# A change to a kernel

A Trainium2 kernel in Tile. Each change is traced through the code before it is run; then its result is given, and at the end why.

## The inputs

From the reference program:

~~~python
kernel_name = 'mk_cond_resid_d1_seqx_r2_c37050'
_drawn_inputs = setup_inputs
def setup_inputs(seed: int=0):
    np.random.seed(seed)
    _w = jnp.asarray
    def _rec_inputs():
        import jax
        import jax.numpy as jnp
        _rk = jax.random.key(seed)
        x = 7.22e-05 + 1 * jax.random.normal(jax.random.fold_in(_rk, 1), (8, 512, 1024), jnp.float32)
        _lenS = 512 - jax.random.randint(jax.random.fold_in(_rk, 7), (8,), 0, max(1, 512 // 4) + 1, jnp.int32)
        _lenS2 = 512 - jax.random.randint(jax.random.fold_in(_rk, 8), (8,), 0, max(1, 512 // 4) + 1, jnp.int32)
        cond_2048 = jax.random.bernoulli(jax.random.fold_in(_rk, 11), 0.5063, (8, 1024)).astype(jnp.float32)
        return (x, cond_2048)
    x, cond_2048 = _rec_inputs()
    def _L0_cond_setup():
        import jax, jax.numpy as jnp
        import numpy as np
        NH = 8
        NEG = -1e+30
        key = jax.random.key(seed)
        k1, k2, k3, k4 = jax.random.split(key, 4)
        B, D, T = (4, 512, 1024)
        x = jax.random.normal(k1, (B, D, T), dtype=jnp.float32)
        mask = jax.random.randint(k2, (B, T), 0, 2).astype(jnp.float32)
        lim = float(np.sqrt(6.0 / (D + D)))
        Wq = jax.random.uniform(k3, (D, D), dtype=jnp.float32, minval=-lim, maxval=lim)
        Wo = jax.random.uniform(k4, (D, D), dtype=jnp.float32, minval=-lim, maxval=lim)
        return {'x': x, 'mask': mask, 'Wq': Wq, 'Wo': Wo}
    _L0_cond_all = _L0_cond_setup()
    _L0_cond_in = {k: v for k, v in _L0_cond_all.items() if k in ('Wq', 'Wo')}
    del _L0_cond_all
    return {'x': x, 'cond_2048': cond_2048, 'L0_cond_Wq': _L0_cond_in['Wq'], 'L0_cond_Wo': _L0_cond_in['Wo']}
def setup_inputs(seed=0):
    import zlib
    import numpy as np
    out = dict(_drawn_inputs(seed))
    spreads = {}
    factors = {}
    for name, (base, spread) in spreads.items():
        noise = np.random.default_rng([zlib.crc32(name.encode()), seed]).standard_normal(out[name].shape)
        drawn = base * np.exp(spread * noise) if base else spread * noise
        out[name] = jnp.asarray(drawn.astype(out[name].dtype))
    for name, factor in factors.items():
        out[name] = (out[name] * factor).astype(out[name].dtype)
    return out
~~~

## The kernel

This version passes the check below. Parts that the changes do not touch are left out, as marked.

~~~python
import math
from collections import defaultdict, deque
from contextlib import ExitStack
import concourse.bass as bass
import concourse.tile as tile
from concourse import mybir
from concourse.masks import make_identity
from concourse._compat import with_exitstack
F32 = mybir.dt.float32
I32 = mybir.dt.int32
BF16 = mybir.dt.bfloat16
AF = mybir.ActivationFunctionType
ALU = mybir.AluOpType
AX = mybir.AxisListType
PSUM = bass.MemoryType.PSUM
# ... lines 16 to 19 left out
Q = 32
SHORT = 544
LONG = 576
TINY = 1e-26
@with_exitstack
def attention_of_all_tokens(ctx, tc, x, mask, out, ident, wqT, woT):
    nc = tc.nc
    B, D, T = x.shape
    P = 128
    DK = D // NH
    SCALE = 1.0 / math.sqrt(DK)
    ND = D // P
    NT = T // P
# ... lines 33 to 35 left out
    A = P // Q
    sb = ctx.enter_context(tc.tile_pool(name="gsb", bufs=2))
    ps = ctx.enter_context(tc.tile_pool(name="gps", bufs=2, space=PSUM))
    dr = ctx.enter_context(tc.tile_pool(name="gdr", bufs=2, space=DRAM))
    def bank(name):
        return ps.tile([P, NB], F32, tag="t", name=name, bufs=4)
    xs, cqs, ncs, npens = {}, {}, {}, {}
    def load_batch(b):
        xs[b] = []
        for c in range(ND):
            xt = sb.tile([P, T], F32, tag="x", name=f"x_{b}_{c}", bufs=ND)
# ... lines 47 to 64 left out
    def prep_tasks(b, pr):
        nm = f"{b}_{pr}"
        qT = sb.tile([P, T], F32, tag="qT", name=f"qT_{nm}", bufs=1)
        def project(n):
            cols = slice(n * NB, (n + 1) * NB)
            pq = bank(f"pq_{nm}_{n}")
            for dc in range(ND):
                nc.tensor.matmul(
                    pq,
                    wqT[:, dc, pr * P : (pr + 1) * P],
                    xs[b][dc][:, cols],
                    start=(dc == 0),
                    stop=(dc == ND - 1),
                )
            nc.scalar.copy(qT[:, cols], pq)
            if n < NN - 1:
                return
            for h in range(2):
                rows = slice(h * DK, (h + 1) * DK)
                q2 = sb.tile([P, T], F32, tag="q2", name=f"q2_{nm}_{h}", bufs=3)
                nc.sync.dma_start(q2[0:DK, :], qT[rows, :])
                nc.sync.dma_start(q2[DK:P, 0:NB], qT[rows, NB:T])
                nc.sync.dma_start(q2[DK:P, NB:T], qT[rows, 0:NB])
                k2 = sb.tile([P, NB], F32, tag="k2", name=f"k2_{nm}_{h}", bufs=3)
                nc.gpsimd.tensor_tensor(k2, q2[:, 0:NB], ncs[b], ALU.mult)
                q2s[b, pr, h], k2s[b, pr, h] = q2, k2
# ... lines 91 to 100 left out
        if (b, pr) not in vds:
# ... lines 102 to 109 left out
    es, rs, sums, ris, tes, rbs, cTs, avs = {}, {}, {}, {}, {}, {}, {}, {}
    def scores(u):
        b, pr, h, c = u
        nm = "%d_%d_%d_%d" % u
        q2, k2 = q2s[b, pr, h], k2s[b, pr, h]
        s = ps.tile([P, T], F32, tag="s", name=f"s_{nm}")
        for r in range(2):
            at = (c * P + r * NB) % T
            nc.tensor.matmul(
                s[:, r * NB : (r + 1) * NB],
                q2[r * DK : (r + 1) * DK, at : at + P],
                k2[r * DK : (r + 1) * DK, :],
                start=True,
                stop=True,
            )
        if c == 0:
            sums[b, pr, h] = sb.tile([P, NT], F32, tag="sum", name=f"sum_{nm}")
            rs[b, pr, h] = sb.tile([P, T // Q, NT, Q], F32, tag="r", name=f"r_{nm}")
        e = sb.tile([P, T], F32, tag="e", name=f"e_{nm}", bufs=3)
        least = sb.tile([P, 1], F32, tag="least", name=f"least_{nm}", bufs=4)
        nc.vector.tensor_tensor_reduce(
            e, s, npens[b], cqs[b][:, c : c + 1], BIG, ALU.add, ALU.min, least
        )
        nc.scalar.activation(
            e, e, AF.Exp, bias=least, scale=-1.0, accum_out=sums[b, pr, h][:, c : c + 1]
        )
        es[u] = e
    def turn(u):
        b, pr, h, c = u
        nc.vector.transpose(
            rs[b, pr, h][:, :, c, :], es.pop(u).rearrange("p (b j) -> p b j", j=Q)
        )
# ... lines 142 to 144 left out
    def shares(head):
        b, pr, h = head
        nm = "%d_%d_%d" % head
        ri = ris.pop(head)
        pt = bank(f"pr_{nm}")
# ... lines 150 to 152 left out
        row = dr.tile([NT, P], F32, tag="row", name=f"row_{nm}")
# ... lines 154 to 160 left out
    def attend(head, part):
        b, pr, h = head
        nm = "%d_%d_%d" % head
# ... lines 164 to 180 left out
        rows = slice(h * DK, (h + 1) * DK)
# ... lines 182 to 208 left out
    def output(b, ec, n):
        nm = f"{b}_{ec}_{n}"
# ... lines 211 to 213 left out
        po = bank(f"po_{nm}")
# ... lines 215 to 229 left out
    with tc.manual_schedule():
# ... lines 231 to 236 left out
        last = None
        for i in range(len(heads) + 1):
            head = heads[i] if i < len(heads) else None
            before = heads[i - 1] if i else None
            if head:
                b, pr, h = head
                if h == 0:
                    nxt = order.index((b, pr)) + 1
# ... lines 245 to 249 left out
            for s in range(NT // 2):
                for c in (2 * s, 2 * s + 1):
# ... lines 252 to 257 left out
                    last = (*head, c) if head else None
# ... lines 259 to 271 left out
def attention_of_kept_tokens(ctx, tc, x, mask, wq, wo, out, ident, wqT, woT, verdict, flag):
    nc = tc.nc
    B, D, T = x.shape
    P = 128
    DK = D // NH
    SCALE = 1.0 / math.sqrt(DK)
    ND = D // P
    NT = T // P
    NB = 512
    NN = T // NB
    A = P // Q
    NQ = 4
    G16 = D // Q
    TQ = T // A
    KQ = TQ // Q
# ... lines 287 to 289 left out
    NC = -(-LONG // P)
    LAST = NC - 1
    LP = LAST * P
    W = NC * P
    assert LP < SHORT <= LP + Q and LONG == LP + DK and DK == P // 2
    NK = KH = END = 0
    sizes, places = [], []
    heads = [slice(h * DK, (h + 1) * DK) for h in range(2)]
    def fit_to(n):
        nonlocal NK, KH, END
        NK, KH, END = n, n // 2, n - LP
        assert DK % END == 0
        sizes[:] = [P] * LAST + [END]
        places[:] = [slice(END + c * P, END + (c + 1) * P) for c in range(LAST)] + [slice(0, END)]
    sb = ctx.enter_context(tc.tile_pool(name="fsb", bufs=2))
    ps = ctx.enter_context(tc.tile_pool(name="fps", bufs=2, space=PSUM))
    dr = ctx.enter_context(tc.tile_pool(name="fdr", bufs=2, space=DRAM))
    keep = ctx.enter_context(tc.tile_pool(name="keep", bufs=1))
    within = keep.tile([P, Q], F32, name="within")
    key = keep.tile([P, NC], F32, name="key")
    kept = keep.tile([P, B], F32, name="kept")
    origin = keep.tile([P, NT], I32, name="origin")
    block_origin = keep.tile([P, B, KQ], I32, name="block_origin")
    pads = keep.tile([P, B, NC], F32, name="pads")
    pens = keep.tile([P, B, NC], F32, name="pens")
    blanks = keep.tile([P, B, NC], F32, name="blanks")
    low = keep.tile([P, 2, LAST], F32, name="low")
    lowest = keep.tile([P, Q], F32, name="lowest")
    sums = [keep.tile([P, 2, NC], F32, name=f"sums_{i}") for i in range(2)]
    ris = [keep.tile([P, Q], F32, name=f"ris_{i}") for i in range(2)]
    turned = keep.tile([B * A, KQ, B * A], F32, name="turned")
    tick = keep.tile([1, 1], F32, name="tick")
    seen = {}
    ranks = dr.tile([B * A, TQ], F32, name="ranks", bufs=1)
    rows_of_x = [dr.tile([T + 1, D], F32, name=f"xd_{b}", bufs=1) for b in range(B)]
    def bank(name, tag="t"):
        return ps.tile([P, NB], F32, tag=tag, name=name, bufs=2)
    weights = {}
    xs, xbars, xins, xcs, searches = {}, {}, {}, {}, {}
    stores = [[], []]
    homes_of_x = [keep.tile([P, G16, TQ], F32, name=f"x_{i}") for i in range(XB)]
    for b in range(B):
        xs[b] = homes_of_x[b % XB]
    def by_quarter(t, a):
        return t.rearrange("(g f) (a n) -> a f g n", f=Q, a=A)[a]
    def load_half(b, r):
        cols = slice(r * TQ // 2, (r + 1) * TQ // 2)
        for a in range(A):
# ... lines 338 to 347 stand in the diff
        )
# ... lines 349 to 358 stand in the diff
        if i == 0:
            xbars[b] = sb.tile([P, G16], F32, tag="xbar", name=f"xbar_{b}")
        cols = slice(i * ND, (i + 1) * ND)
        nc.vector.tensor_reduce(xbars[b][:, cols], xs[b][:, cols, :], axis=AX.X, op=ALU.add)
    def place_ranks(b):
        if b:
            rank = sb.tile([P, T], F32, tag="rank", name=f"rank_{b}", bufs=1)
        else:
            rank = ps.tile([P, 2, NB], F32, tag="s", name="rank_0").rearrange("p r n -> p (r n)")
        found = sb.tile([P, NC], F32, tag="found", name=f"found_{b}")
        if b:
            source = sb.tile([P, NC], I32, tag="source", name=f"source_{b}")
        else:
            source = keep.tile([P, NC], I32, name="source_0")
        searches[b] = rank, found, source
    def load_ranks(b, queue=None):
        place_ranks(b)
        (queue or nc.sync).dma_start(
# ... lines 377 to 379 left out
    def search(b, i, by_sign=False):
        rank, found, source = searches[b]
        junk = sb.tile([P, T], BF16, tag="junk", name=f"junk_{b}_{i}", bufs=1)
        col = slice(i, i + 1)
        n = T - i * P
        if by_sign:
# ... lines 386 to 393 left out
            nc.vector.tensor_scalar(
                source[:, col], found[:, col], 0.5, i * P + n / 2, ALU.mult, ALU.add
            )
            return
        nc.vector.tensor_scalar(
            junk[:, :n], rank[:, i * P :], key[:, col], 0.0, ALU.is_le, ALU.add, accum_out=found[:, col]
        )
        nc.vector.tensor_scalar(source[:, col], found[:, col], float(i * P), None, ALU.add)
# ... lines 402 to 408 stand in the diff
        if i == 0:
            xins[b] = []
        xin = sb.tile([P, D], F32, tag="xin", name=f"xin_{b}_{i}", bufs=NC)
        nc.gpsimd.indirect_dma_start(
            out=xin[:n, :],
            out_offset=None,
            in_=rows_of_x[b],
            in_offset=bass.IndirectOffsetOnAxis(ap=searches[b][2][:n, i : i + 1], axis=0),
        )
        xins[b].append(xin)
    def place_tokens(b):
        if b not in xcs:
            xcs[b] = sb.tile([P, ND, NK + 1], F32, tag="xc", name=f"xc_{b}", bufs=2)
    def collect(b, i, tag="t", copy=None):
# ... lines 423 to 425 left out
        pt = bank(f"xc_{b}_{i}", tag)
        for d in range(ND):
            nc.tensor.transpose(
                pt[:, d * n : (d + 1) * n], xin[:n, d * P : (d + 1) * P], ident[:n, :n]
            )
        (copy or nc.vector.tensor_copy)(
            xcs[b][:, :, i * P : i * P + n],
            pt[:, : ND * n].rearrange("p (d n) -> p d n", d=ND),
        )
    def put_mean(b):
        place_tokens(b)
        pm = bank(f"mean_{b}")
# ... lines 438 to 441 left out
        nc.vector.tensor_scalar(xcs[b][:, :, NK], pm[:, :ND], 1.0 / T, None, ALU.mult)
    qTs, qms, vs, tops, biases, shares = {}, {}, {}, {}, {}, {}
    def project(pair, hf):
        b, pr = pair
        nm = f"{b}_{pr}"
        if hf == 0:
            qTs[pair] = sb.tile([P, W], F32, tag="qT", name=f"qT_{nm}", bufs=2)
        qT = qTs[pair]
        n = KH + hf
        pq = bank(f"pq_{nm}_{hf}")
        for d in range(ND):
            nc.tensor.matmul(
                pq[:, :n],
                wqT[:, d, pr * P : (pr + 1) * P],
                xcs[b][:, d, hf * KH : hf * KH + n],
                start=(d == 0),
                stop=(d == ND - 1),
            )
        note(nc.scalar.copy(qT[:, hf * KH : (hf + 1) * KH], pq[:, :KH]))
        if hf == 1:
            nc.scalar.copy(
                qT[:, NK:W].rearrange("p (r k) -> p r k", k=END),
                pq[:, KH - END : KH].unsqueeze(1).to_broadcast([P, (W - NK) // END, END]),
            )
            qms[pair] = sb.tile([P, 1], F32, tag="qm", name=f"qm_{nm}", bufs=4)
            nc.vector.tensor_copy(qms[pair], pq[:, KH : KH + 1])
    def turn_values(pair, last):
        nm = "%d_%d" % pair
# ... lines 470 to 473 left out
        at, n = (LAST, 1) if last else (0, LAST)
        pt = bank(f"v_{nm}_{at}")
# ... lines 476 to 483 left out
    def square(pair):
        sq = sb.tile([P, NC, P], F32, tag="sq", name="sq_%d_%d" % pair, bufs=1)
        nc.scalar.activation(sq, vs[pair], AF.Square)
        return sq
    def top_of(pair, sq):
        nm = "%d_%d" % pair
        lengths = sb.tile([P, 2 * NC], F32, tag="len", name=f"len_{nm}")
        nc.vector.tensor_reduce(
# ... lines 492 to 494 left out
            op=ALU.add,
# ... lines 496 to 498 left out
    def bias_of(pair):
        b, pr = pair
        nm = f"{b}_{pr}"
        pt = bank(f"top_{nm}")
        nc.tensor.transpose(pt[:, :P], tops.pop(pair).to_broadcast([P, P]), ident)
        m = sb.tile([P, 1], F32, tag="m", name=f"m_{nm}")
        note(nc.vector.tensor_reduce(m, pt[:, :P], axis=AX.X, op=ALU.max))
        nc.vector.tensor_scalar(m, m, -SCALE, None, ALU.mult)
        biases[pair] = sb.tile([P, NC], F32, tag="bias", name=f"bias_{nm}")
        nc.vector.tensor_scalar(biases[pair], pens[:, b, :], m, None, ALU.add)
    def blank_share(pair):
        b, pr = pair
        nm = f"{b}_{pr}"
        share = sb.tile([P, NC], F32, tag="share", name=f"share_{nm}")
        nc.scalar.activation(share, biases[pair], AF.Exp)
        nc.vector.tensor_tensor(share, share, blanks[:, b, :], ALU.mult)
        nc.vector.tensor_tensor(share, pads[:, b, :], share, ALU.subtract)
        shares[pair] = share
    es, rbs, plain, cTs, avs, begun = {}, {}, {}, {}, {}, set()
    reader = [None, None]
# ... lines 519 to 529 stand in the diff
                    for r in range(2):
                        to = slice(r * DK, (r + 1) * DK)
                        at = c * P + r * DK
                        nc.tensor.matmul(
                            s[h][to, hf, :KH],
                            qT[heads[h], at : at + DK],
                            qT[heads[h], hf * KH : (hf + 1) * KH],
# ... lines 537 to 545 stand in the diff
                    to = slice(hf * DK, (hf + 1) * DK)
                    nc.tensor.matmul(
                        s[to, h, :KH],
                        qT[heads[h], LP : LP + DK],
                        qT[heads[h], hf * KH : (hf + 1) * KH],
# ... lines 551 to 557 stand in the diff
                of[h],
                AF.Exp,
                bias=biases[pair][:, c : c + 1],
                scale=SCALE,
                accum_out=acc[:, h, c : c + 1],
            )
        es[pair, c] = e
    def weigh(pair, c, cross):
        v, e = vs[pair], es[pair, c]
        first = (pair, c) not in begun
        begun.add((pair, c))
        if c == 0 and first:
            avs[pair] = [bank("av_%d_%d_%d" % (*pair, hf), "av") for hf in range(2)]
        for r in range(2):
            rows = slice(r * DK, (r + 1) * DK)
            hf = r ^ cross
            for h in range(2):
                mm = nc.tensor.matmul(
                    avs[pair][hf][heads[h], :KH],
                    v[rows, c, heads[h]],
                    e[rows, h, hf, :] if c < LAST else e[rows, h, :],
                    start=(c == 0 and first),
                    stop=(c == LAST),
                )
                if reader[1]:
                    tc.add_manual_dep(mm.ins, reader[1], behind, reason="other row tiles' banks")
# ... lines 584 to 594 stand in the diff
        weigh(pair, c - 1, cross)
    def place_contexts(pair):
        cTs[pair] = sb.tile([P, NK], F32, tag="cT", name="cT_%d_%d" % pair, bufs=2 * ND - 1)
        return cTs[pair]
    def end_values(pair):
        cT = place_contexts(pair)
        for hf, av in enumerate(avs.pop(pair)):
            nc.scalar.copy(cT[:, hf * KH : (hf + 1) * KH], av[:, :KH])
    def end_values_last(pair):
        cT = place_contexts(pair)
        for hf, av in enumerate(avs.pop(pair)):
            cols = slice(hf * KH, (hf + 1) * KH)
            nc.vector.tensor_tensor(cT[:, cols], av[:, :KH], plain[pair][:, cols], ALU.mult)
        nc.vector.tensor_copy(cT[:, NK - 1 : NK], qms.pop(pair))
    def spread(pair, inv):
        rb = sb.tile([P, W], F32, tag="rb", name="rb_%d_%d" % pair)
        rbs[pair] = rb.rearrange("p (c a j) -> p a c j", a=A, j=Q)
        plain[pair] = rb
        for at, n in ((0, LAST), (LAST, 1)):
            pt = bank("rb_%d_%d" % (pair[1], at))
            for i in range(n):
                for h in range(2):
                    nc.tensor.matmul(
                        pt[h * DK : (h + 1) * DK, i * P : (i + 1) * P],
                        inv[:, h, at + i : at + i + 1].to_broadcast([P, DK]),
                        ident,
# ... lines 621 to 623 left out
            nc.scalar.copy(rb[:, at * P : (at + n) * P], pt[:, : n * P])
    def inverses(pair):
        b, pr = pair
        acc, ri = sums[pr % 2], ris[pr % 2]
        nc.vector.tensor_tensor(
            acc, acc, shares.pop(pair).unsqueeze(1).to_broadcast([P, 2, NC]), ALU.add
# ... lines 630 to 637 left out
        b, pr = pair
# ... lines 639 to 642 left out
        row = dr.tile([P, Q], F32, tag="row", name=f"row_{b}_{pr}")
# ... lines 644 to 649 left out
    def sum_last(pair):
        rb = rbs[pair]
        end = rb[:, 0, LAST, :]
        nc.vector.tensor_tensor(end, end, rb[:, A // 2, LAST, :], ALU.add)
# ... lines 654 to 656 left out
    def contexts(pair):
        sum_last(pair)
        cT, rb = cTs[pair], rbs.pop(pair)
        full = cT[:, :LP].rearrange("p (c a j) -> p a c j", a=A, j=Q)
        nc.vector.tensor_tensor(full, full, rb[:, :, :LAST, :], ALU.mult)
        nc.vector.tensor_tensor(cT[:, LP:], cT[:, LP:], rb[:, 0, LAST, :END], ALU.mult)
        nc.vector.tensor_copy(cT[:, NK - 1 : NK], qms.pop(pair))
    ods, gs, wholes, pos = {}, {}, {}, {}
    def place_outputs(b):
        if b not in ods:
            ods[b] = dr.tile([NK, D], F32, tag="od", name=f"od_{b}")
        return ods[b]
    def output(b, i, k, of=2):
        n = sizes[i]
        parts = P // n
        w = D // parts
        if k == 0:
            pos[b, i] = bank(f"po_{b}_{i}")
        po = pos[b, i]
        for pr in range(k * ND // of, (k + 1) * ND // of):
            for j in range(parts):
                nc.tensor.matmul(
                    po[j * n : (j + 1) * n, :w],
                    cTs[b, pr][:, i * P : i * P + n],
                    woT[:, pr, j * w : (j + 1) * w],
                    start=(pr == 0),
                    stop=(pr == ND - 1),
                )
        if k + 1 < of:
            return
# ... lines 687 to 723 stand in the diff
                block_origin[a * Q : (a + 1) * Q, :, :],
                turned.rearrange("t k (b a) -> t b k a", a=A)[:, :, :, a],
            )
        by_chunk = turned[:, :, (B - 1) * A : B * A].rearrange("t (h k) a -> t k a h", h=2)
        for k in range(A):
            nc.vector.tensor_copy(
                origin[k * Q : (k + 1) * Q, :].rearrange("t (a h) -> t a h", h=2),
                by_chunk[:, k, :, :],
            )
    def fetch(b, i, at):
        hold(at)
        g = sb.tile([P, D], F32, tag="g", name=f"g_{b}_{i}", bufs=GB)
        nc.gpsimd.indirect_dma_start(
            out=g,
            out_offset=None,
            in_=ods[b],
# ... lines 740 to 742 left out
    def finish_block(b, i):
        whole = sb.tile([P, G16, Q], F32, tag="whole", name=f"whole_{b}_{i}", bufs=2)
        nc.vector.transpose(whole, gs.pop((b, i)).rearrange("p (g f) -> p g f", f=Q))
        part = xs[b][:, :, i * Q : (i + 1) * Q]
        nc.gpsimd.tensor_tensor(part, whole, part, ALU.add)
        n = KQ // 2
        if (i + 1) % n == 0:
            cols = slice((i + 1 - n) * Q, (i + 1) * Q)
            def store():
                for a in range(A):
                    nc.sync.dma_start(
                        by_quarter(out[b], a)[:, :, cols], xs[b][a * Q : (a + 1) * Q, :, cols]
                    )
            stores[0].append(store)
    def load_last():
        xs[B] = homes_of_x[B % XB].rearrange("p (d r) n -> p d (r n)", d=ND)
        for d in range(ND):
            nc.sync.dma_start(xs[B][:, d, :], x[B - 1, d * P : (d + 1) * P, :])
    def fetch_last(b):
# ... lines 762 to 772 stand in the diff
    def finish_tokens(b, i):
        xr = xs[B][:, :, i * P : (i + 1) * P]
        pt = bank(f"o_{b}_{i}", ("t", "av")[i % 2])
        for d in range(ND):
            cols = slice(d * P, (d + 1) * P)
            nc.tensor.transpose(pt[:, cols], gs[b, i][:, cols], ident)
        nc.vector.tensor_tensor(xr, pt.rearrange("p (d t) -> p d t", d=ND), xr, ALU.add)
# ... lines 780 to 782 left out
    def issue_stores():
        for store in stores[1]:
            store()
        stores[1] = stores[0]
        stores[0] = []
    pairs = [(b, pr) for b in range(B) for pr in range(ND)]
    def load_weights(w, nm, queue=None):
        ws = []
        for e in range(ND):
            t = sb.tile([P, D], F32, tag="g", name=f"{nm}_{e}", bufs=GB)
            (queue or nc.sync).dma_start(t, w[e * P : (e + 1) * P, :])
            ws.append(t)
        return ws
    def load_wo():
        weights["wo"] = load_weights(wo, "wo")
    def turn_weights(wT, nm, d, tag="t"):
        pt = bank(f"{nm}_t{d}", tag)
        for e in range(ND):
            nc.tensor.transpose(
                pt[:, e * P : (e + 1) * P], weights[nm][e][:, d * P : (d + 1) * P], ident
            )
        nc.scalar.copy(wT[:, d, :], pt)
    def early():
# ... lines 806 to 813 stand in the diff
        upto = sb.tile([P, 3, TQ], F32, tag="e", name="upto", bufs=4)
        order = upto[:, 2, :]
        at = keep.tile([P, 2], F32, name="at")
        fold = keep.tile([P, 1], F32, name="fold")
        before = keep.tile([BA, B, A], F32, name="before")
        same = keep.tile([BA, B], F32, name="same")
# ... lines 820 to 831 left out
        count(order, [[1, TQ]], 0)
# ... lines 833 to 837 left out
        nc.gpsimd.tensor_copy(before, same.unsqueeze(2).to_broadcast([BA, B, A]))
        where(before, before, [[A, B], [1, A]], ALU.is_gt, 0, -1)
        count(key, [[P, NC]], 1)
        for ri in ris:
            nc.gpsimd.memset(ri, 1.0)
        nc.vector.tensor_scalar(at, at, fold, None, ALU.add)
# ... lines 844 to 846 left out
        spread = sb.tile([BA, 3, TQ], F32, tag="e", name="spread", bufs=4)
# ... lines 848 to 853 left out
        pt = bank("mcol_t")
# ... lines 855 to 859 left out
        nc.scalar.copy(mcol, pt[:, : 2 * BA])
        pr = bank("rank_t")
        for h in range(2):
            nc.tensor.matmul(
                pr[:BA, :TQ], mcol[:, h * BA : (h + 1) * BA], upto[:, h, :], start=(h == 0), stop=False
            )
        nc.tensor.matmul(
            pr[:BA, :TQ], before.rearrange("p b a -> p (b a)"), spread[:, 0, :], start=False, stop=True
        )
        pk = bank("kept_t", "av")
        nc.tensor.matmul(pk[:, 0:B], spread[:, 0, :P], same, start=True, stop=True)
        nc.tensor.matmul(pk[:, B : B + 1], spread[:, 1, :P], ones[:, 0:1], start=True, stop=True)
        rank = keep.tile([BA, TQ], F32, name="rank_row")
        nc.scalar.copy(rank, pr[:BA, :TQ])
# ... lines 874 to 876 left out
        for a in range(A):
            nc.tensor.matmul(
                searches[0][0][:, a * TQ : (a + 1) * TQ],
                ident[:BA, a : a + 1].to_broadcast([BA, P]),
# ... lines 881 to 886 left out
        nc.vector.tensor_scalar(most[:, 1:2], pk[:, B : B + 1], float(T), None, ALU.mult)
        nc.vector.tensor_scalar(key[DK:P, LAST:NC], key[DK:P, LAST:NC], float(-DK), None, ALU.add)
        seen["between"] = keep.tile([P, NC], F32, name="between")
        nc.vector.tensor_scalar(seen["between"], key, 0.5, None, ALU.add)
        nc.vector.tensor_reduce(most[:, 0:1], kept, axis=AX.X, op=ALU.max)
        nc.vector.tensor_tensor(most[:, 0:1], most[:, 0:1], most[:, 1:2], ALU.add)
        nc.vector.tensor_scalar(verdict, most[:, 0:1], float(2 * T), None, ALU.min)
# ... lines 894 to 910 stand in the diff
        seen["zero"] = sb.tile([1, D], F32, tag="oc", name="zero", bufs=OB)
        nc.gpsimd.memset(seen["zero"], 0.0)
        for b in range(B):
            end_rows(b)
        for b in range(B):
            nc.vector.tensor_scalar(pads[:, b, :], key, kept[:, b : b + 1], None, ALU.is_ge)
# ... lines 917 to 922 stand in the diff
        nc.vector.tensor_scalar(
            blanks[:DK, :, LAST], kept[:DK, :], -1.0, float(KH), ALU.mult, ALU.add
        )
        nc.vector.tensor_scalar(blanks[:DK, :, LAST], blanks[:DK, :, LAST], 0.0, None, ALU.max)
        nc.vector.tensor_scalar(
            blanks[DK:P, :, LAST], kept[DK:P, :], -1.0, float(NK), ALU.mult, ALU.add
        )
        nc.vector.tensor_scalar(
            blanks[DK:P, :, LAST], blanks[DK:P, :, LAST], float(KH), None, ALU.min
        )
    def place_all():
        mrow, rank = seen["mrow"], seen["rank"]
        homes = sb.tile([B * A, 2, TQ], F32, tag="oc", name="homes", bufs=OB)
        home, wrap = homes[:, 0, :], homes[:, 1, :]
        seen["home"] = home
        nc.vector.tensor_scalar(home, rank, float(-NK), None, ALU.add)
# ... lines 939 to 944 left out
        nc.vector.tensor_scalar(home, home, float(NK - 1 + END), None, ALU.add)
        nc.vector.tensor_scalar(wrap, home, float(NK), float(-NK), ALU.is_ge, ALU.mult)
        nc.vector.tensor_tensor(home, home, wrap, ALU.add)
    def turn_places():
        nc.vector.transpose(turned, seen["home"].rearrange("p (t k) -> p k t", k=KQ))
    def plan():
        todo = defaultdict(list)
        held = {}
        def put(b, pr, c, task, *args, rank=0):
            todo[b, pr, c].append((rank, task, args))
        def squares(pair):
            turn_values(pair, True)
            held[pair] = square(pair)
        def bias_and_share(pair):
            bias_of(pair)
# ... lines 960 to 966 stand in the diff
            put(b, pr, 4, lambda pair: top_of(pair, held.pop(pair)), ahead, rank=0)
            put(b, pr, 4, bias_and_share, ahead, rank=6.5)
        for n in range(1, B):
            b = n - 2
            if n == 1:
                finds = [(0, 0, 0), (0, 0, 1), (0, 0, 1), (0, 1, 2), (0, 1, 4)]
                turns = [(0, 0, 2), (0, 0, 4), (0, 1, 0), (0, 1, 1)]
                feats = [(0, 1, 2), (0, 1, 4), (0, 2, 0), (0, 2, 1)]
                takes = [(0, 1, 3), (0, 1, 3), (0, 1, 4), (0, 2, 0), (0, 2, 1)]
                mean = (0, 2, 4)
                turned = [(0, 2, 2), (0, 2, 2), (0, 2, 4), (0, 2, 4), (0, 2, 4)]
            else:
                put(b, 1, 3, load_ranks, n)
                put(b, 2, 0, load_half, n, 0)
                put(b, 3, 0, load_half, n, 1)
                finds = [(b, 3, 1), (b, 3, 2), (b, 3, 4), (b + 1, 0, 1), (b + 1, 0, 4)]
# ... lines 983 to 992 stand in the diff
                put(*feats[i], add_features, n, i, rank=8)
            for i in range(NC):
                put(*finds[i], search, n, i, rank=8)
                put(*takes[i], gather, n, i, (takes[i][:2], takes[i][2]), rank=2)
                put(*turned[i], collect, n, i, rank=6)
            put(*mean, put_mean, n, rank=5.5)
        for b in range(B - 1):
            nxt = b + 1
            if b < B - 2:
                for i in range(LAST):
                    first = (nxt, i, 4) if i == 0 else (nxt, i, 3)
                    then = (nxt, 1, 0) if i == 0 else (nxt, i, 4)
                    put(*first, output, b, i, 0, rank=6)
                    put(*then, output, b, i, 1, rank=4.5 if i == 0 else 6)
                put(nxt, 3, 2, output, b, LAST, 0, 1, rank=6)
                slots = [(0, 0), (0, 1), (0, 2), (0, 3), (0, 4), (1, 0), (1, 1), (1, 2)]
                ends = [(0, 4), (1, 0), (1, 1), (1, 2), (1, 4), (2, 0), (2, 1), (2, 2)]
                slots = [(nxt + 1, *at) for at in slots]
                ends = [(nxt + 1, *at) for at in ends]
            else:
                put(nxt, 0, 4, output, b, 0, 0, 1, rank=6)
                put(nxt, 1, 2, output, b, LAST, 0, 1, rank=6)
# ... lines 1015 to 1030 stand in the diff
        put(0, 3, 0, place_all, rank=8)
        put(0, 3, 0, turn_places, rank=8.1)
        put(0, 3, 1, place_blocks, rank=8)
        return todo
    def late(n):
        fit_to(n)
        ods.clear()
        begun.clear()
        reader[:] = None, None
        for i in range(NC):
# ... lines 1041 to 1043 left out
        nc.gpsimd.tensor_copy(xs[1][:, 0, 0:1], xins[0][LAST - 1][:, 0:1])
        for r in range(2):
            load_half(1, r)
        put_mean(0)
        for i in range(NC):
            collect(0, i, ("t", "av")[i % 2], nc.scalar.copy)
        for hf in range(2):
# ... lines 1051 to 1058 stand in the diff
        for p, pair in enumerate(pairs):
            b, pr = pair
            before = pairs[p - 1] if p else None
            final = p + 1 == len(pairs)
            for c in range(NC):
                scores(pair, c)
                weigh_behind(pair, before, c)
                if c == 0 and before:
                    end_values(before)
                    if final:
                        inv = inverses(before)
                    else:
                        invert(before)
# ... lines 1072 to 1075 left out
                if final and c == 1:
                    spread(before, inv)
                    contexts(before)
                if before and not final and c == 3 and pr and b:
                    contexts(before)
                for rank, task, args in tasks:
                    if 5 <= rank < 8:
                        task(*args)
                if before and not final and c == 3 and not (pr and b):
                    contexts(before)
                for rank, task, args in tasks:
                    if rank >= 8:
                        task(*args)
# ... lines 1089 to 1102 stand in the diff
        )
        nc.vector.tensor_reduce(worst[:, 1:2], lowest, axis=AX.X, op=ALU.min)
        nc.vector.tensor_tensor(worst[:, 0:1], worst[:, 0:1], worst[:, 1:2], ALU.min)
        pt = bank("worst_t")
        nc.tensor.transpose(pt[:1, :P], worst[:, 0:1], ident)
        one = sb.tile([1, 1], F32, tag="one", name="one")
# ... lines 1109 to 1115 stand in the diff
    return early, late
@with_exitstack
def turn_all_weights(ctx, tc, weights, ident):
    nc = tc.nc
    P, ND, D = weights[0][1].shape
    sb = ctx.enter_context(tc.tile_pool(name="wsb", bufs=2 * ND))
    ps = ctx.enter_context(tc.tile_pool(name="wps", bufs=2, space=PSUM))
    for k, (w, wT) in enumerate(weights):
        rows = []
        for e in range(ND):
            t = sb.tile([P, D], F32, tag="w", name=f"w_{k}_{e}")
            nc.sync.dma_start(t, w[e * P : (e + 1) * P, :])
            rows.append(t)
        for d in range(ND):
            pt = ps.tile([P, D], F32, tag="wt", name=f"wt_{k}_{d}")
            for e in range(ND):
                nc.tensor.transpose(
                    pt[:, e * P : (e + 1) * P], rows[e][:, d * P : (d + 1) * P], ident
                )
            nc.scalar.copy(wT[:, d, :], pt)
@with_exitstack
def kernel_body(
# ... lines 1138 to 1141 left out
    wq: bass.AP,
    wo: bass.AP,
    out: bass.AP,
):
    nc = tc.nc
    B, D, T = x.shape
    P = 128
    ND = D // P
    const = ctx.enter_context(tc.tile_pool(name="const", bufs=1))
    ident = const.tile([P, P], F32, name="ident")
    wqT = const.tile([P, ND, D], F32, name="wqT")
    woT = const.tile([P, ND, D], F32, name="woT")
# ... lines 1154 to 1171 left out
def kernel(**inputs):
# ... lines 1173 to 1179 left out
    for name in _INS:
        a = _np.ascontiguousarray(inputs[name])
        arrays[f"in_{name}_dram"] = a
        args.append(nc.dram_tensor(f"in_{name}_dram", a.shape, _mybir.dt.from_np(a.dtype), kind="ExternalInput").ap())
    for i, (shape, dtype) in enumerate(_OUTS):
        dt = _mybir.dt.from_np(_np.dtype(dtype))
        args.append(nc.dram_tensor(f"out_{i}_dram", shape, dt, kind="ExternalOutput").ap())
# ... lines 1187 to 1191 left out
~~~

## The check

Each version is built for the chip and then run in the instruction-level simulator with its race detector on. The run must end, and the outputs must be finite and agree with the reference within bounds. A version can fail by a data race, a semaphore race, a deadlock, NaN or inf, wrong values, a read of memory that it has not written, or a refusal by the build. The simulator fills memory that was never written with NaN and refuses most reads of bytes that still belong to an earlier tile. Tile gives a tile its slot at its first write; tiles of one tag take their slots in the order in which the code first writes them, while other ready work may be reordered; a deadlock over slots is found when the kernel is built.

## Change 1, to the kernel above

~~~diff
--- before.py
+++ after.py
@@ -338,10 +338,31 @@
             nc.sync.dma_start(
                 xs[b][a * Q : (a + 1) * Q, :, cols], by_quarter(x[b], a)[:, :, cols]
             )
-    def turn(b, i, now=False):
+    def load_first(g):
+        queue = nc.scalar if g % 3 == 2 else nc.sync
+        queue.dma_start(
+            xs[0][:, g, :], x[0, g * Q : (g + 1) * Q, :].rearrange("f (a n) -> a f n", a=A)
+        )
+    def turn_first():
         n = TQ // NQ
-        tag, bufs = ("e", 4) if b == 0 and i > 1 else ("xt", 2)
-        xt = sb.tile([P, n // Q, D], F32, tag=tag, name=f"xt_{b}_{i}", bufs=bufs)
+        tags = (("xt", 2), ("xt", 2), ("e", 4), ("e", 4))
+        xts = [
+            sb.tile([P, n // Q, D], F32, tag=tag, name=f"xt_0_{i}", bufs=bufs)
+            for i, (tag, bufs) in enumerate(tags)
+        ]
+        to = rows_of_x[0][:T, :].rearrange("(p k) c -> p k c", p=P)
+        for h in range(2):
+            gs_of = slice(h * G16 // 2, (h + 1) * G16 // 2)
+            for i, xt in enumerate(xts):
+                nc.vector.transpose(
+                    xt.rearrange("p k (g f) -> p k g f", f=Q)[:, :, gs_of, :],
+                    xs[0][:, gs_of, i * n : (i + 1) * n].rearrange("p g (k t) -> p k g t", t=Q),
+                )
+                if h:
+                    nc.sync.dma_start(to[:, i * n // Q : (i + 1) * n // Q, :], xt)
+    def turn(b, i):
+        n = TQ // NQ
+        xt = sb.tile([P, n // Q, D], F32, tag="xt", name=f"xt_{b}_{i}", bufs=2)
         nc.vector.transpose(
             xt.rearrange("p k (g f) -> p k g f", f=Q),
             xs[b][:, :, i * n : (i + 1) * n].rearrange("p g (k t) -> p k g t", t=Q),
@@ -349,10 +370,7 @@
         def store():
             to = rows_of_x[b][:T, :].rearrange("(p k) c -> p k c", p=P)
             nc.sync.dma_start(to[:, i * n // Q : (i + 1) * n // Q, :], xt)
-        if now:
-            store()
-        else:
-            stores[1].append(store)
+        stores[1].append(store)
     def end_rows(b):
         nc.gpsimd.dma_start(rows_of_x[b][T : T + 1, :], seen["zero"])
     def add_features(b, i):
@@ -402,7 +420,8 @@
     def hold(at):
         if at:
             pair, c = at
-            nc.gpsimd.tensor_copy(tick, sums[pair[1] % 2][0:1, 0, c : c + 1])
+            e = es[pair, c]
+            nc.gpsimd.tensor_copy(tick, e[0:1, 0, 0, 0:1] if c < LAST else e[0:1, 0, 0:1])
     def gather(b, i, at=None):
         hold(at)
         n = sizes[i]
@@ -519,11 +538,10 @@
     behind = mybir.DependencyInfo(mybir.DependencyClass.Sync, mybir.DependencyReason.DATA)
     def note(read):
         reader[0] = reader[0] or read.ins.name
-    def scores(pair, c):
+    raw = {}
+    def products(pair, c):
         qT, nm = qTs[pair], "%d_%d_%d" % (*pair, c)
-        acc = sums[pair[1] % 2]
         if c < LAST:
-            e = sb.tile([P, 2, 2, KH], F32, tag="e", name=f"e_{nm}", bufs=4)
             s = [ps.tile([P, 2, NB], F32, tag="s", name=f"s_{nm}_{h}") for h in range(2)]
             for hf in range(2):
                 for h in range(2):
@@ -537,9 +555,8 @@
                             start=True,
                             stop=True,
                         )
-            of = [t[:, :, :KH] for t in s]
+            raw[pair, c] = [t[:, :, :KH] for t in s]
         else:
-            e = sb.tile([P, 2, KH], F32, tag="el", name=f"el_{nm}")
             s = ps.tile([P, 2, NB], F32, tag="s", name=f"s_{nm}")
             for h in range(2):
                 for hf in range(2):
@@ -551,7 +568,17 @@
                         start=True,
                         stop=True,
                     )
-            of = [s[:, h, :KH] for h in range(2)]
+            raw[pair, c] = [s[:, h, :KH] for h in range(2)]
+    def scores(pair, c):
+        if (pair, c) not in raw:
+            products(pair, c)
+        of = raw.pop((pair, c))
+        nm = "%d_%d_%d" % (*pair, c)
+        acc = sums[pair[1] % 2]
+        if c < LAST:
+            e = sb.tile([P, 2, 2, KH], F32, tag="e", name=f"e_{nm}", bufs=4)
+        else:
+            e = sb.tile([P, 2, KH], F32, tag="el", name=f"el_{nm}")
         for h in range(2):
             nc.scalar.activation(
                 e[:, h],
@@ -584,11 +611,12 @@
                     reader[1] = None
     def weigh_behind(pair, before, c):
         cross = c in (2, 4)
+        if c == 0 and not before:
+            return
         reader[1], reader[0] = reader[0], None
         if c == 0:
-            if before:
-                weigh(before, LAST - 1, cross)
-                weigh(before, LAST, cross)
+            weigh(before, LAST - 1, cross)
+            weigh(before, LAST, cross)
             return
         if c > 1:
             weigh(pair, c - 2, cross)
@@ -687,37 +715,42 @@
         od = place_outputs(b)
         oc = sb.tile([P, D], F32, tag="oc", name=f"oc_{b}_{i}", bufs=OB)
         nc.scalar.copy(oc[:, :w], po[:, :w])
-        for j in range(parts):
-            nc.gpsimd.dma_start(od[places[i], j * w : (j + 1) * w], oc[j * n : (j + 1) * n, :w])
+        nc.gpsimd.dma_start(od[places[i], :].rearrange("n (j w) -> j n w", j=parts), oc[:, :w])
     partials = {}
     def begin_output(b, i):
         n = sizes[i]
+        parts = P // n
+        w = D // parts
         po = bank(f"pa_{b}_{i}")
         for pr in range(ND - 1):
-            nc.tensor.matmul(
-                po[:n, :],
-                cTs[b, pr][:, i * P : i * P + n],
-                woT[:, pr, :],
-                start=(pr == 0),
-                stop=(pr == ND - 2),
-            )
+            for j in range(parts):
+                nc.tensor.matmul(
+                    po[j * n : (j + 1) * n, :w],
+                    cTs[b, pr][:, i * P : i * P + n],
+                    woT[:, pr, j * w : (j + 1) * w],
+                    start=(pr == 0),
+                    stop=(pr == ND - 2),
+                )
         pa = sb.tile([P, D], F32, tag="xin", name=f"pa_{b}_{i}", bufs=NC)
-        note(nc.scalar.copy(pa[:n, :], po[:n, :]))
+        note(nc.scalar.copy(pa[:, :w], po[:, :w]))
         partials[i] = pa
     def end_output(b, i, tag):
         n = sizes[i]
+        parts = P // n
+        w = D // parts
         od = place_outputs(b)
         po = bank(f"po_{b}_{i}", tag)
-        nc.tensor.matmul(
-            po[:n, :],
-            cTs[b, ND - 1][:, i * P : i * P + n],
-            woT[:, ND - 1, :],
-            start=True,
-            stop=True,
-        )
+        for j in range(parts):
+            nc.tensor.matmul(
+                po[j * n : (j + 1) * n, :w],
+                cTs[b, ND - 1][:, i * P : i * P + n],
+                woT[:, ND - 1, j * w : (j + 1) * w],
+                start=True,
+                stop=True,
+            )
         oc = sb.tile([P, D], F32, tag="oc", name=f"oc_{b}_{i}", bufs=OB)
-        nc.vector.tensor_tensor(oc[:n, :], po[:n, :], partials[i][:n, :], ALU.add)
-        nc.sync.dma_start(od[places[i], :], oc[:n, :])
+        nc.vector.tensor_tensor(oc[:, :w], po[:, :w], partials[i][:, :w], ALU.add)
+        nc.sync.dma_start(od[places[i], :].rearrange("n (j w) -> j n w", j=parts), oc[:, :w])
     def place_blocks():
         for a in range(A):
             nc.vector.tensor_copy(
@@ -762,11 +795,11 @@
         for i in range(NT):
             tag, bufs = ("xin", NC) if i < NT - GB else ("g", GB)
             g = sb.tile([P, D], F32, tag=tag, name=f"g_{b}_{i}", bufs=bufs)
-            rows = min(NK, END + (i + 1) * P)
+            rows = min(NK, END + (i // 2 + 1) * TQ)
             nc.gpsimd.indirect_dma_start(
                 out=g,
                 out_offset=None,
-                in_=ods[b],
+                in_=ods[b][:rows, :],
                 in_offset=bass.IndirectOffsetOnAxis(ap=origin[:, i : i + 1], axis=0),
             )
             gs[b, i] = g
@@ -806,8 +839,8 @@
         BA = B * A
         mrow = keep.tile([BA, TQ], F32, name="mrow")
         nc.sync.dma_start(mrow, mask.rearrange("b (a n) -> (b a) n", a=A))
-        for r in range(2):
-            load_half(0, r)
+        for g in range(G16):
+            load_first(g)
         make_identity(nc, ident)
         ones = keep.tile([BA, P], F32, name="ones")
         nc.gpsimd.memset(ones, 1.0)
@@ -894,17 +927,12 @@
         nc.vector.tensor_reduce(
             within, ident.rearrange("p (a f) -> p f a", a=A), axis=AX.X, op=ALU.add
         )
-        for i in range(NQ):
-            turn(0, i, True)
-            if i == 1:
-                weights["wq"] = load_weights(wq, "wq")
+        turn_first()
+        weights["wq"] = load_weights(wq, "wq")
         for i in range(NC):
             search(0, i, True)
         for d in range(ND):
             turn_weights(wqT, "wq", d, ("t", "av")[d % 2])
-        warm = bank("warm")
-        for i in range(6):
-            nc.tensor.matmul(warm, ident, wqT[:, i % ND, :], start=True, stop=True)
         nc.vector.memset(low, 1.0)
         nc.vector.memset(lowest, 1.0)
         nc.vector.memset(flag, 1)
@@ -917,6 +945,10 @@
         nc.vector.tensor_scalar(pens, pads, NEG, None, ALU.mult)
         for i in range(ND):
             add_features(0, i)
+    def warm(n):
+        pt = bank("warm")
+        for i in range(n):
+            nc.tensor.matmul(pt, ident, wqT[:, i % ND, :], start=True, stop=True)
     def count_blanks():
         for c in range(LAST):
             nc.vector.tensor_scalar(blanks[:, :, c], kept, -1.0, float(NK), ALU.mult, ALU.add)
@@ -960,7 +992,8 @@
             blank_share(pair)
         for p, (b, pr) in enumerate(pairs[:-1]):
             ahead = pairs[p + 1]
-            put(b, pr, 0, project, ahead, 0, rank=5)
+            if p:
+                put(b, pr, 0, project, ahead, 0, rank=5)
             put(b, pr, 1, project, ahead, 1, rank=5)
             put(b, pr, 2, turn_values, ahead, False, rank=5)
             put(b, pr, 3, squares, ahead, rank=5)
@@ -983,10 +1016,10 @@
                 turns = [(b, 2, 4), (b, 3, 0), (b + 1, 0, 0), (b + 1, 0, 1)]
                 feats = [(0, 2), (1, 0), (1, 1), (2, 1)]
                 feats = [(b + 1, *at) for at in feats]
-                takes = [(0, 3), (0, 4), (1, 0), (1, 1), (1, 2)]
+                takes = [(0, 3), (0, 4), (1, 3), (1, 4), (1, 4)]
                 takes = [(b + 1, *at) for at in takes]
                 mean = (b + 1, 2, 2)
-                turned = [(1, 2), (1, 2), (2, 2), (2, 2), (2, 0)]
+                turned = [(1, 2), (1, 2), (2, 2), (2, 2), (2, 1)]
                 turned = [(b + 1, *at) for at in turned]
             for i in range(NQ):
                 put(*turns[i], turn, n, i, rank=8)
@@ -1015,16 +1048,16 @@
                 put(nxt, 1, 3, output, b, 1, 0, 1, rank=6)
                 put(nxt, 1, 4, output, b, 2, 0, 1, rank=6)
                 put(nxt, 2, 3, output, b, 3, 0, 1, rank=6)
-                slots = [(nxt, 2, 4)] + [(nxt, 3, (i + 1) // 2) for i in range(NT - 1)]
-                ends = [(nxt, 3, c) for c in (1, 2, 3, 4, 4)]
+                slots = [(nxt, 2, 4)] * 2 + [(nxt, 3, i // 2) for i in range(NT - 2)]
+                ends = [(nxt, 3, 1 + i // 2) for i in range(NT)]
             for i in range(NT):
                 put(*slots[i], fetch, b, i, (slots[i][:2], slots[i][2]), rank=3)
             for i, at in enumerate(ends):
                 put(*at, finish_block, b, i, rank=8)
         last = B - 1
         put(last, 1, 3, load_last)
-        for i in range(NC):
-            put(last, 3, (1, 2, 3, 4, 4)[i], begin_output, last, i, rank=7)
+        for i in range(LAST):
+            put(last, 3, 1 + i, begin_output, last, i if i < LAST - 1 else LAST, rank=7)
         for d in range(ND):
             put(0, 3, 3 + d // 2, turn_weights, woT, "wo", d, rank=7)
         put(0, 2, 1, load_wo)
@@ -1051,8 +1084,12 @@
             project(pairs[0], hf)
         turn_values(pairs[0], False)
         turn_values(pairs[0], True)
+        products(pairs[0], 0)
+        project(pairs[1], 0)
+        warm(2)
         top_of(pairs[0], square(pairs[0]))
         bias_of(pairs[0])
+        warm(3)
         blank_share(pairs[0])
         todo = plan()
         inv = None
@@ -1089,14 +1126,13 @@
                 issue_stores()
         last = pairs[-1]
         weigh_behind(None, last, 0)
+        begin_output(B - 1, LAST - 1)
         spread(last, inverses(last))
+        issue_stores()
         sum_last(last)
         end_values_last(last)
-        for j, i in enumerate((0, LAST, *range(1, LAST))):
+        for j, i in enumerate((LAST, *range(LAST))):
             end_output(B - 1, i, ("t", "av")[j % 2])
-        for i in range(5, NT):
-            finish_block(B - 2, i)
-        issue_stores()
         worst = sb.tile([P, 2], F32, tag="worst", name="worst")
         nc.vector.tensor_reduce(
             worst[:, 0:1], low.rearrange("p h c -> p (h c)"), axis=AX.X, op=ALU.min
@@ -1109,7 +1145,6 @@
         nc.vector.tensor_reduce(one, pt[:1, :P], axis=AX.X, op=ALU.min)
         nc.vector.tensor_scalar(one, one, TINY, None, ALU.is_lt)
         nc.vector.tensor_copy(flag, one)
-        issue_stores()
         fetch_last(B - 1)
         for i in range(NT):
             finish_tokens(B - 1, i)
~~~

### Trace

1. Hunks in order.
- `load_first`: new load of batch 0 into `xs[0]`, one DMA per feature group, on the sync or scalar queue.
- `turn_first`: four `xt` tiles (tags "xt", "xt", "e", "e"), each written in two halves and stored to `rows_of_x[0]`; `turn` loses `now`.
- `hold` reads `es[pair, c]` instead of `sums`.
- `scores` is split into `products` (PSUM tag "s") and the exponent.
- `weigh_behind` returns early for the first pair.
- `output`, `begin_output`, `end_output`: partition-split matmuls, one rearranged store to `od`.
- `fetch_last`: new `rows`, gather source cut to `[:rows, :]`.
- `early`: new loads, `turn_first`, warm-up removed; `warm(n)` added on tag "t".
- `plan`: `project`, `takes`, `turned`, `slots`, `ends`, `begin_output` moved.
- `late`: earlier `products` and `project`; tail reordered, one `issue_stores` fewer.

2. Constants: B=8, D=512, T=1024, P=128, Q=32, ND=4, NT=8, A=4, G16=16, TQ=256, KQ=8, NQ=4, NC=5, LAST=4, LP=512. NK is 544 (END=32, KH=272).

3. Does `load_first` keep the layout of `load_half`? `by_quarter(t, a)` is "(g f) (a n) -> a f g n", written to `xs[b][a*Q:(a+1)*Q, :, cols]`. So partition a*32+f, group g, column n holds feature g*32+f, token a*256+n. The new source is "f (a n) -> a f n", shape [4,32,256], into `xs[0][:, g, :]`, shape [128,256]. In element order partition a*32+f gets token a*256+n. g=0..15 covers every group. The rearranged side is DRAM, so the SBUF partition stays in dim 0. The operands differ in rank, with 32768 elements each; whether the builder pairs them is not decided by the printed lines.

4. `turn_first`: n=64, tiles [128,2,512]. h=0 writes groups 0..7, h=1 groups 8..15, and the store follows `if h`, after both halves. For i=3 the source columns are 192..256 and the target is `to[:, 6:8, :]`; four stores cover k=0..7. All four tiles are live together. Tag "xt" has 2 slots for 2 tiles. Tag "e" has 4 slots for `upto`, `spread`, `xt_0_2`, `xt_0_3`: four, so no slot wait closes a cycle. Each operand is a partition dim and three free dims, with 32-wide inner blocks. The wq load now follows, and `turn_weights` reads it afterwards.

5. `hold`: is `es[pair, c]` written before the read? `scores(pair, c)` opens each trip and sets `es[pair, c] = e`; tasks run later in that trip. `e` is SBUF, legal for GpSimd. `e[0:1,0,0,0:1]` (c<4) and `e[0:1,0,0:1]` (c=4) are both [1,1], written by the h=0 activation. The extra reader only delays release of the slot.

6. `products(pairs[0], 0)` takes both "s" slots (pool bufs 2). Its readers are the activations in the first `scores`, which need `biases[pairs[0]]`. The bias chain uses tag "t", not "s", so it does not wait on them. `rank_0` on tag "s" was read by the searches in `early`. PSUM stays at 4+2+2 banks. Tag "t" order: `pq_0_1_0`, warm, `top_0_0`, warm; each is consumed or merely released before two more follow. `project(pairs[1], 0)` takes the second "qT" slot, and `if p:` drops its duplicate. `warm` writes a full [128,512] bank with start and stop.

7. Row tiles. The Trainium skill, page "PSUM — Partial Sum Buffer", states that different row tiles may not write one bank together. The early return keeps `reader[0]`, noted by the copies in `project`, until c=1, where the first `weigh` gets the manual dependency. At c=0 of the first pair no `weigh` ran before either, so no wait is lost. In the tail, `weigh_behind(None, last, 0)` has `before` set and proceeds.

8. Split output matmuls. For i<4, parts=1 and w=512, as before. For i=4, END=32: parts=4, w=128, partitions 0,32,64,96. Does one group's `start` clear another's bits? The same skill page gives the zero region as bank × written quadrants; each j owns whole quadrants, so the groups stay independent. These are column tiles on one row tile. All 128 partitions of `po[:, :w]` are written before the copy. `partials[4][:, :w]` has the same split as `end_output`. The store "n (j w) -> j n w" puts partition j*n+r at row r, columns j*w onward, which matches.

9. `fetch_last`. Token order in `origin`: `turned[t,k,(b a)] = home[(b a), t*8+k]`. `origin[k*32+t, a*2+h]` takes index h*4+k, so the token is a*256+t*8+h*4+k. Column i therefore spans the whole quarter i//2. The bound END+(i//2+1)*256 fits: i=0,1 gives 288 (END=32); i=2 gives 544; later trips are capped at NK. A kept token in quarter 0 has rank near 256 at most and home END+rank-1, below or at the edge of 288. A masked token gets NK-1+END wrapped to END-1=31. Lines 844 to 846 fix whether rank is inclusive and are left out. `places` puts kept position p at row END+p with p≤255, so row 287 is the largest. Rows 0..287 come from chunks 4, 0, 1, all stored earlier in program order; Tile tracks them through the sliced source.

10. `takes` and `turned`. Gathers: i=0 (0,3), 1 (0,4), 2 (1,3), 3 and 4 (1,4). Finds end at (0,4) with rank 8. Collects: (1,2), (1,2), (2,2), (2,2), (2,1), each after its gather. Tag "xin" has 5 slots for 5 gathers. `xcs[b+2]` is first projected at pair (b+1,3), c=0. The last `turn` store is queued at (b+1,0,1) into `stores[1]` and issued by the `issue_stores()` printed in the loop, ahead of (0,3); this timing is unchanged.

11. Batch 6 fetches: two at (7,2,4), then two each at (7,3,0), (7,3,1), (7,3,2). Ends: two each at (7,3,1..4), all eight blocks. Peak live "g" tiles: four before (7,3,1), six at (7,3,1) since rank 3 precedes rank 8, six again at (7,3,2). GB is left out. The old plan had 1+1+2=4 at (7,3,1), then 3+2=5, then 4+2=6 at (7,3,3), so six already fitted in the passing version. The last `output` of batch 6 is at (7,2,3), before the first fetch.

12. Are all stores issued? Blocks 3 and 7 finish at (7,3,2) and (7,3,4). A store enters `stores[0]`, moves at the next call, and is issued at the one after. If the call runs per trip, block 7's store moves at the end of c=4 and the tail call issues it. If it runs per pair, both move at the pair's end and the tail call issues both. Either reading is complete. `load_last` overwrites `homes_of_x[B % XB]` at an unchanged place.

13. `begin_output`: chunks 0,1,2,4 at c=1..4, chunk 3 in the tail; all five `partials` exist before `end_output` (4,0,1,2,3). They read `cTs[7,0..2]`; `contexts(before)` runs at final c=1, ahead of rank 7. Five "xin" slots hold five partials, freed by `end_output` before `fetch_last` reuses them.

14. No certain fault was found. The riskiest new access is the gather from `ods[b][:rows, :]`, closed by `rows = min(NK, END + (i // 2 + 1) * TQ)`, which matches the quarter-wide token order. The residual risks, in order, are a build refusal of the rank-mismatched DMAs, then an index at the bound. The forecast is a pass.

Verdict before the run: it passes the check (chance of passing: 72 in 100).

### Result

The version passed the check. It also gave the right result on a Trainium2 chip.

## Why change 1 passed

A near version failed with a data race:

~~~text
PsumBankConflict: PSUM bank conflict (core 0): PE WRITE(av_7_3_0_7087) and the earlier PE WRITE(av_7_3_0_7087) both use PSUM bank 3, partitions 0-31, and nothing orders them: the earlier instruction is PE instruction #3221 and engine PE is only synchronized with PE instructions through #3210. PSUM collision: two Tensor Engine matmuls from different row tiles (stationary operands at SBUF partitions 64 and 0, tiling mode 64x64) write the same PSUM bank quadrant (partitions 0-63 and 0-63) without ordering. The PE array runs different row tiles of one tiling mode concurrently; on trn2 this is NRT error 1004 (PSUM_COLLISION) at 4 or more fp32 columns per matmul and silently wrong sums at 1-2 colu [cut]
~~~

From that version to this one:

~~~diff
--- before.py
+++ after.py
@@ -421,5 +421,6 @@
         if at:
             pair, c = at
-            nc.gpsimd.tensor_copy(tick, sums[pair[1] % 2][0:1, 0, c : c + 1])
+            e = es[pair, c]
+            nc.gpsimd.tensor_copy(tick, e[0:1, 0, 0, 0:1] if c < LAST else e[0:1, 0, 0:1])
     def gather(b, i, at=None):
         hold(at)
@@ -795,5 +796,5 @@
             tag, bufs = ("xin", NC) if i < NT - GB else ("g", GB)
             g = sb.tile([P, D], F32, tag=tag, name=f"g_{b}_{i}", bufs=bufs)
-            rows = min(NK, END + (i + 1) * P)
+            rows = min(NK, END + (i // 2 + 1) * TQ)
             nc.gpsimd.indirect_dma_start(
                 out=g,
@@ -945,4 +946,8 @@
         for i in range(ND):
             add_features(0, i)
+    def warm(n):
+        pt = bank("warm")
+        for i in range(n):
+            nc.tensor.matmul(pt, ident, wqT[:, i % ND, :], start=True, stop=True)
     def count_blanks():
         for c in range(LAST):
@@ -1052,6 +1057,6 @@
         last = B - 1
         put(last, 1, 3, load_last)
-        for i in range(LAST - 1):
-            put(last, 3, 1 + i, begin_output, last, i, rank=7)
+        for i in range(LAST):
+            put(last, 3, 1 + i, begin_output, last, i if i < LAST - 1 else LAST, rank=7)
         for d in range(ND):
             put(0, 3, 3 + d // 2, turn_weights, woT, "wo", d, rank=7)
@@ -1082,6 +1087,8 @@
         products(pairs[0], 0)
         project(pairs[1], 0)
+        warm(2)
         top_of(pairs[0], square(pairs[0]))
         bias_of(pairs[0])
+        warm(3)
         blank_share(pairs[0])
         todo = plan()
@@ -1122,5 +1129,4 @@
         begin_output(B - 1, LAST - 1)
         spread(last, inverses(last))
-        begin_output(B - 1, LAST)
         issue_stores()
         sum_last(last)
~~~

The fragile place is `weigh` on the last pair. `hf = r ^ cross` picks the "av" bank for row tile r. `cross` is true at c=4 and false in the tail call `weigh_behind(None, last, 0)`. Bank `av_7_3_0` therefore passes from the tile at partition 64 to the tile at partition 0.

The message states the rule, and so does the Trainium skill, page "PSUM — Partial Sum Buffer": different row tiles of one tiling mode may not write one bank quadrant unordered.

The code orders them with `tc.add_manual_dep(mm.ins, reader[1], behind, ...)`. This fires only if a `note(...)` was recorded since the previous `weigh_behind` that did not return early. The last pair has no `project` or `bias_of` ahead of it (`pairs[:-1]`), so among the printed lines its notes come from `note(nc.scalar.copy(pa[:, :w], po[:, :w]))` in `begin_output`.

The near version looped over `range(LAST - 1)`, covering c=1, 2, 3. Trip c=4 left `reader[0]` empty, so the tail's first matmul got no edge. Bank `av_7_3_0` passes from partition 64 to partition 0 only at c=3 and in the tail, and c=3 had the note from c=2, so the pair named is a c=4 write at partition 64 and that matmul. The near version on a chip: not run.

This version loops over `range(LAST)` and puts chunk `LAST` at c=4. The copy waits for matmuls issued after the c=4 weighs, and the tail waits for the copy. The kernel before the change was protected by `(1, 2, 3, 4, 4)[i]`.

The trace in hindsight. Right outcome, partly wrong cause. Step 7 cited the row-tile rule but closed the tail with "has `before` set and proceeds", without asking who fills `reader[0]`. Step 13 listed the deciding c=4 `begin_output` only for `partials` and slots, and step 14 ranked the gather bound as riskiest.

Step 9 is false in "the token is a*256+t*8+h*4+k". That is the row of `rows_of_x`; the token is a*256+(h*4+k)*32+t. The bound of 288 still holds.

Steps 9 (rank) and 11 (`GB`, order of rank 3) rested on left-out lines. Step 12 left the frequency of `issue_stores` open, but the diff prints the call as the last line of the body of `for c in range(NC)`, so it runs once per trip. The result settles the rank-mismatched DMAs and the bound for these inputs.

To carry over. When scheduled tasks are moved in a kernel where row tiles alternate on one PSUM bank behind a manual dependency, list for each switch of tile which task supplies the dependency's source. Check the last trip and the tail in particular.
